# Causal multi-head attention gated by a routed LoRA branch, with residual

A Trainium2 kernel in raw Bass, and a series of changes to it. Each change is traced through the code, then its result is given.

The kernel normalises `x` and walks one static list, `plan`, which every engine reads in the same order and whose `Normed` jobs fill the transposed `xT` halves. Each `Score` step fills a bank of `st` that ScalarE has seeded with the negated row maximum, ScalarE takes two Exps of it, and a later `Value` step accumulates into a bank of `zb`. `RowMax`, `Project`, `ProjectV`, `Sums` and `Out` jobs rotate through the `aux` banks, released by `aux_free`, and the codes of `SCHEDULE` place most of them among the 80 `Score` steps of each pair of heads. GpSimd keeps the column sums and splits weights into high and low halves, while row maxima travel through DRAM to be broadcast into `maxrow`. After the last pair the routed LoRA branch is computed in `ffn_banks`, gated by Silu, multiplied into `acc` and added to `x`; counting semaphores order all of it.

## The inputs

The reference program's inputs, by name, type and shape:

~~~text
L0_attn_x: float32 [1, 2048, 256]
L0_attn_W_K: float32 [16, 128, 256]
L0_attn_W_Q: float32 [16, 128, 256]
L0_attn_W_V: float32 [16, 128, 256]
L0_attn_W_O: float32 [256, 2048]
L0_ffn_W_base: float32 [256, 256]
L0_ffn_b_base: float32 [256]
L0_ffn_router_W: float32 [8, 256]
L0_ffn_A: float32 [8, 16, 256]
L0_ffn_Bw: float32 [8, 256, 16]
~~~

## The kernel

This version passes the check below.

~~~python
from collections import namedtuple
from contextlib import ExitStack
import concourse.bass as bass
from concourse import mybir
ALU = mybir.AluOpType
ACT = mybir.ActivationFunctionType
AX = mybir.AxisListType.X
F32 = mybir.dt.float32
F32R = mybir.dt.float32r
BF16 = mybir.dt.bfloat16
P = 128
TB = 4
BW = TB * P
LAG = 3
PROBS = LAG + 1
SCORE_BANKS = 3
SEED_AHEAD = 2
AUX_BANKS = 3
MASKED = -1.0e10
SCALING = 2.0
EPS = 1e-5
Score = namedtuple("Score", "n head g kt")
Value = namedtuple("Value", "n head g kt")
RowMax = namedtuple("RowMax", "aux head g q c last")
Project = namedtuple("Project", "aux ev which head b")
ProjectV = namedtuple("ProjectV", "aux ev pair b half")
SplitZ = namedtuple("SplitZ", "gi")
Sums = namedtuple("Sums", "aux gi")
Out = namedtuple("Out", "aux gi half")
Normed = namedtuple("Normed", "aux ev c b")
Base = namedtuple("Base", "b")
def number(kinds):
    plan, aux, ev = [], 0, 0
    for kind, args in kinds:
        if kind in (Normed, Project, ProjectV):
            plan.append(kind(aux, ev, *args))
            ev += 1
        elif kind in (RowMax, Sums, Out):
            plan.append(kind(aux, *args))
        else:
            plan.append(kind(*args))
            continue
        aux += 1
    return plan, aux, ev
def row_maxes(head, g, blocks=None):
    return [(RowMax, (head, g, q, c)) for c in (range(g + 1) if blocks is None else blocks) for q in range(TB)]
def mark_last(kinds):
    left = {}
    for kind, args in kinds:
        if kind is RowMax:
            left[args[:2]] = left.get(args[:2], 0) + 1
    whole = {args[:2] for kind, args in kinds if kind is RowMax and args[3] == args[1]}
    marked = []
    for kind, args in kinds:
        if kind is RowMax:
            left[args[:2]] -= 1
            args += (left[args[:2]] == 0 and args[:2] in whole,)
        marked.append((kind, args))
    return marked
def start_jobs(NB):
    kinds = [(Normed, (c, b)) for b in range(NB) for c in range(2)]
    kinds += [(Project, (w, 0, b)) for b in range(2) for w in "kq"] + [(Project, ("q", 0, 2))]
    return kinds + row_maxes(0, 0) + row_maxes(0, 1) + row_maxes(0, 2, (0, 1))
SCHEDULE = (
    "V11 w | w V01 V00 | w | Pk02 Pq03 V10 v z7 s7 | "
    "v o70 | v o71 | M0212 M0222 v Z0 Pk03 | v M0202 S0 M0232 | M0330 M0320 v | M0332 v M0310 | M0311 O00 v M0322 "
    "| v M0302 | "
    "M0312 O01 v M0300 | v | M0323 Pq10 v Z1 Pq11 V21 M0303 | v | M0313 v S1 | M0333 v | v M0331 Pk10 | M0321 v "
    "M0301 | V20 O10 M1010 v | v M1000 M1030 | v M1020 O11 M1100 | v | "
    "M1110 v | v | v M1130 Z2 V30 V31 Pk11 | v | v | M1111 M1121 v Pq12 | v S2 | M1210 M1220 v O20 | v | "
    "M1211 v | v M1101 | v M1200 M1120 | v | M1231 v O21 M1131 | v | M1201 v M1221 M1230 | "
    "v | v | v Z3 | v S3 Pk12 | "
    "O30 v | Pq13 O31 v | M1232 v M1222 Z4 | Pk13 M1212 v | S4 M1300 v M1202 | M1332 M1322 O40 v M1310 | v "
    "M1302 M1312 O41 | v M1321 | "
    "v M1330 | M1303 v | M1323 v Pq20 Z5 Pq21 Pk20 | v S5 M1331 | v | M1311 v M1301 O50 | v | M2010 v M1320 | "
    "v M1333 M1313 | v | M2100 O51 M2020 v | v M2120 | "
    "v M2000 | v | v M2130 M2110 Pk21 Z6 | v S6 | v | M2121 v M2030 | Pq22 O60 v | v | M2131 M2200 v O61 | v "
    "| v | M2111 v M2101 | v M2211 | v | M2221 v | M2201 v M2230 M2220 M2210 M2231 "
)
AFTER_LAST = "w w w z7 s7 o70 o71"
def plan_program(PAIRS, NB):
    steps = [(h, g, kt) for h in range(2 * PAIRS) for g in range(NB) for kt in range(TB * (g + 1))]
    listed = SCHEDULE.split("|")
    tiles, groups = len(steps) // PAIRS, 2 * NB
    assert NB == 4 and len(listed) == tiles
    kinds, values = start_jobs(NB), iter(range(len(steps)))
    def follow(codes, i):
        for code in codes.split():
            what, digits = code[0], tuple(int(digit) for digit in code[1:] if digit.isdigit())
            if what in "wzso" and i == 0:
                continue
            if what in "vw":
                m = next(values)
                kinds.append((Value, (m, *steps[m])))
            elif what in "ZSOzso":
                gi = (i if what.isupper() else i - 1) * groups + digits[0]
                kinds.append(({"Z": SplitZ, "S": Sums, "O": Out}[what.upper()], (gi, *digits[1:])))
            elif what == "V":
                kinds.append((ProjectV, (i, *digits)))
            elif 2 * i + digits[0] < 2 * PAIRS:
                head = 2 * i + digits[0]
                which = (code[1], head) if what == "P" else (head,)
                kinds.append(({"P": Project, "M": RowMax}[what], (*which, *digits[1:])))
    for n, step in enumerate(steps):
        kinds.append((Score, (n, *step)))
        follow(listed[n % tiles], n // tiles)
    follow(AFTER_LAST, PAIRS)
    assert next(values, None) is None
    kinds.insert(kinds.index((Sums, (groups * PAIRS - 1,))), (Base, (0,)))
    return number(mark_last(kinds))
def attention_layer(nc, x, wqk, wv, wo, ffn_w, lora_b, bias, out):
    S, D = x.shape[1], x.shape[2]
    DC = D // P
    NT, NB = S // P, S // BW
    H = wqk.shape[1]
    PAIRS = H // 2
    E = 8
    R = lora_b.shape[0] // E
    FW = D + E + E * R
    SCALE = float(P) ** -0.5
    assert DC == 2 and NT == TB * NB and H % 2 == 0 and E * R == P
    plan, AUX_JOBS, _ = plan_program(PAIRS, NB)
    TILES = 2 * TB * NB * (NB + 1) // 2
    GROUPS = 2 * NB
    with ExitStack() as ctx:
        def sb(name, shape, dt=F32):
            return ctx.enter_context(nc.sbuf_tensor(name, shape, dt))
        def sem(name):
            return ctx.enter_context(nc.semaphore(name))
        xT_hi, xT_lo = (sb(f"xT_{s}", [P, DC, S], F32R) for s in ("hi", "lo"))
        kT_hi, kT_lo = (sb(f"kT_{s}", [P, 6, BW], F32R) for s in ("hi", "lo"))
        qT_hi, qT_lo = (sb(f"qT_{s}", [P, NB, BW], F32R) for s in ("hi", "lo"))
        v_hi, v_lo = (sb(f"v_{s}", [P, NT, 2 * P], F32R) for s in ("hi", "lo"))
        probs = sb("probs", [P, PROBS, BW])
        p_hi, p_lo = (sb(f"p_{s}", [P, PROBS, BW], F32R) for s in ("hi", "lo"))
        z_hi, z_lo = (sb(f"z_{s}", [P, BW], F32R) for s in ("hi", "lo"))
        colsum = sb("colsum", [P, 2, BW])
        partmax = sb("partmax", [P, NB, TB, NB])
        rowmax = sb("rowmax", [P, NB, TB])
        maxrow = sb("maxrow", [P, NB, BW])
        rinv = sb("rinv", [P, 2, TB])
        acc = sb("acc", [P, NT, D])
        wraw = sb("wraw", [P, 3, BW])
        wqk_hi, wqk_lo = (sb(f"wqk_{s}", [P, 2, 2, DC, P], F32R) for s in ("hi", "lo"))
        wv_hi, wv_lo = (sb(f"wv_{s}", [P, DC, 2 * P], F32R) for s in ("hi", "lo"))
        wo_hi, wo_lo = (sb(f"wo_{s}", [P, 2, D], F32R) for s in ("hi", "lo"))
        ident = sb("ident", [P, P])
        ident_bf = sb("ident_bf", [P, P], BF16)
        mask_bf = sb("mask_bf", [P, P], BF16)
        mask_rows = sb("mask_rows", [P, BW])
        zeros = sb("zeros", [P, P])
        wait_slot = sb("wait_slot", [P, AUX_BANKS])
        ones = sb("ones", [P, P])
        ones_r = sb("ones_r", [P, P], F32R)
        stats = sb("stats", [P, NT, 6])
        moments = sb("moments", [P, NT, 2])
        rstd = sb("rstd", [P, 6, NT])
        rank = sb("rank", [P, TB, E])
        route = sb("route", [P, 6, TB, E])
        routed = sb("routed", [P, TB, E * R])
        rT_hi, rT_lo = (sb(f"rT_{s}", [P, TB, P], F32R) for s in ("hi", "lo"))
        gate = sb("gate", [P, 2, TB, D])
        masked_row = gate[:, :, :, :].rearrange("p a t d -> p (a t d)")[:, 0:AUX_BANKS * BW]\
            .rearrange("p (k n) -> p k n", k=AUX_BANKS)
        ps = ctx.enter_context(nc.psum_tensor("ps", [P, 8, BW], F32))
        st = [ps[:, k, :] for k in range(SCORE_BANKS)]
        zb = [ps[:, SCORE_BANKS + k, :] for k in range(2)]
        aux = [ps[:, SCORE_BANKS + 2 + k, :] for k in range(AUX_BANKS)]
        max_dram = nc.dram_tensor("max_dram", (H * NB, BW), F32, kind="Internal").ap()
        x_in = [sem(f"x_in{b}") for b in range(NB)]
        wqk_in, wv_in, wo_in = sem("wqk_in"), sem("wv_in"), sem("wo_in")
        weight_hi = sem("weight_hi")
        wqk_ready, wv_ready, wo_ready = sem("wqk_ready"), sem("wv_ready"), sem("wo_ready")
        consts = sem("consts")
        made = sem("made")
        moments_done = sem("moments_done")
        sqrt_done = sem("sqrt_done")
        normed = sem("normed")
        acc_clear = sem("acc_clear")
        aux_full = sem("aux_full")
        aux_hi = sem("aux_hi")
        aux_free = sem("aux_free")
        max_ready = sem("max_ready")
        max_out = sem("max_out")
        max_spread = [sem(f"max_spread{g}") for g in range(NB)]
        bits_set = sem("bits_set")
        seeded = sem("seeded")
        scores_ready = sem("scores_ready")
        probs_ready = sem("probs_ready")
        hi_ready = sem("hi_ready")
        lo_ready = sem("lo_ready")
        sum_done = sem("sum_done")
        z_full = sem("z_full")
        z_hi_ready, z_lo_ready = sem("z_hi_ready"), sem("z_lo_ready")
        ffn_in = sem("ffn_in")
        ffn_w_ready = sem("ffn_w_ready")
        base_full = sem("base_full")
        routing = sem("routing")
        routed_ready = sem("routed_ready")
        routedT = sem("routedT")
        routedT_hi, routedT_lo = sem("routedT_hi"), sem("routedT_lo")
        lora_done = sem("lora_done")
        gated = sem("gated")
        x_again = [sem(f"x_again{k}") for k in range(2)]
        attended = sem("attended")
        result = sem("result")
        stored = sem("stored")
        def k_slot(head, b):
            return NB + b if head % 2 and b < 2 else b
        scores = [job for job in plan if isinstance(job, Score)]
        def columns(t):
            return P * (t.kt % TB) if t.kt // TB == t.g else 0
        def tiles_until(gi):
            return gi // GROUPS * TILES + sum(TB * (k % NB + 1) for k in range(gi % GROUPS + 1))
        def mm3(dst, w_hi, w_lo, m_hi, m_lo, first=True, last=True, seed=False):
            nc.tensor.matmul(dst, w_hi, m_hi, start=first, stop=False, skip_group_check=seed)
            nc.tensor.matmul(dst, w_hi, m_lo, start=False, stop=False, skip_group_check=seed)
            return nc.tensor.matmul(dst, w_lo, m_hi, start=False, stop=last, skip_group_check=seed)
        def ffn_banks(b):
            return ps[:, TB * (b % 2):TB * (b % 2 + 1), :]
        def routed_T(b):
            return ffn_banks(b + 1)[:, TB - 1, :].rearrange("p (t n) -> p t n", t=TB)
        def f32(ap):
            return ap.bitcast(F32)
        def evacuated(job):
            src = aux[job.aux % AUX_BANKS]
            if isinstance(job, Normed):
                cols = slice(job.b * BW, (job.b + 1) * BW)
                return src, xT_hi[:, job.c, cols], xT_lo[:, job.c, cols]
            if isinstance(job, ProjectV):
                t = TB * job.b + 2 * job.half
                return (src.rearrange("p (t n) -> p t n", t=2), v_hi[:, t:t + 2, :], v_lo[:, t:t + 2, :])
            hi, lo = (qT_hi, qT_lo) if job.which == "q" else (kT_hi, kT_lo)
            slot = job.b if job.which == "q" else k_slot(job.head, job.b)
            return src, hi[:, slot, :], lo[:, slot, :]
        block = ctx.enter_context(nc.Block())
        @block.sync
        def _(sp):
            xt = x[0].rearrange("(b t p) d -> b p t d", p=P, t=TB)
            for b in range(NB):
                sp.dma_start(acc[:, TB * b:TB * (b + 1), :], xt[b]).then_inc(x_in[b], 16)
                if b == 0:
                    sp.dma_start(wraw[:, 0, :], wqk[:, 0, :]).then_inc(wqk_in, 16)
                    sp.dma_start(wraw[:, 1, :], wv[:, 0, :]).then_inc(wv_in, 16)
                    sp.dma_start(wraw[:, 2, :], wo[:, 0, :]).then_inc(wo_in, 16)
            def weights(raw, src, nth, ready, count, arrived):
                sp.wait_ge(ready, count)
                sp.dma_start(wraw[:, raw, :], src[:, nth, :]).then_inc(arrived, 16)
            def ffn_weights():
                sp.wait_ge(wqk_ready, H)
                sp.wait_ge(wv_ready, PAIRS)
                sp.wait_ge(wo_ready, PAIRS)
                for c in range(DC):
                    sp.dma_start(wraw[:, c, 0:FW], ffn_w[:, c, :]).then_inc(ffn_in, 16)
                sp.dma_start(wraw[:, 2, 0:D], lora_b).then_inc(ffn_in, 16)
                sp.dma_start(wraw[:, 2, D:2 * D], bias.partition_broadcast(P)).then_inc(ffn_in, 16)
            blocks = 0
            for job in plan:
                if isinstance(job, RowMax) and job.last:
                    blocks += 1
                    row = max_dram[job.head * NB + job.g]
                    sp.wait_ge(max_ready, blocks)
                    sp.dma_start(row.rearrange("(p t) -> p t", t=TB), rowmax[:, job.g, :]).then_inc(max_out, 16)
                    sp.wait_ge(max_out, 16 * blocks)
                    if job.head:
                        sp.wait_ge(seeded, tiles_until((job.head - 1) * NB + job.g))
                    sp.dma_start(maxrow[:, job.g, :], row.partition_broadcast(P)).then_inc(max_spread[job.g], 16)
                if not isinstance(job, Score):
                    continue
                i, at, last = job.n // TILES, job.n % TILES, job.n // TILES == PAIRS - 1
                if at == 0:
                    weights(0, wqk, 2 * i + 1, wqk_ready, 2 * i + 1, wqk_in)
                if at == 1 and not last:
                    weights(1, wv, i + 1, wv_ready, i + 1, wv_in)
                if at == 10 and not last:
                    weights(2, wo, i + 1, wo_ready, i + 1, wo_in)
                if at == 12 and not last:
                    weights(0, wqk, 2 * i + 2, wqk_ready, 2 * i + 2, wqk_in)
                if at == 12 and last:
                    ffn_weights()
            out_t = out[0].rearrange("(b t p) d -> b p t d", p=P, t=TB)
            sp.wait_ge(lo_ready, PAIRS * TILES)
            sp.wait_ge(sum_done, PAIRS * TILES)
            for b in range(NB):
                k = b % 2
                if b >= 2:
                    sp.wait_ge(result, b - 1)
                sp.dma_start(probs[:, 2 * k:2 * k + 2, :].rearrange("p a (t d) -> p (a t) d", d=D), xt[b])\
                  .then_inc(x_again[k], 16)
                if b:
                    sp.wait_ge(result, b)
                    sp.dma_start(out_t[b - 1], acc[:, TB * (b - 1):TB * b, :]).then_inc(stored, 16)
            sp.wait_ge(result, NB)
            sp.dma_start(out_t[NB - 1], acc[:, TB * (NB - 1):, :]).then_inc(stored, 16)
            sp.wait_ge(stored, 16 * NB)
        @block.gpsimd
        def _(pool):
            def split_weights(raw, hi, lo, arrived, count, nth, ready):
                pool.wait_ge(arrived, count)
                nc.gpsimd.tensor_tensor(hi, raw, zeros[:, 0:1].broadcast_to([P, raw.shape[-1]]), ALU.add)\
                  .then_inc(weight_hi, 1)
                pool.wait_ge(weight_hi, nth)
                nc.gpsimd.tensor_tensor(lo, raw, f32(hi), ALU.subtract).then_inc(ready, 1)
            def flat(t):
                return t.rearrange("p a b -> p (a b)") if len(t.shape) == 3 else t.rearrange("p a b c -> p (a b c)")
            nc.gpsimd.memset(ident[:, :], 0.0).then_inc(made, 1)
            nc.gpsimd.memset(ident_bf[:, :], 0.0).then_inc(made, 1)
            nc.gpsimd.memset(mask_bf[:, :], 0.0).then_inc(made, 1)
            nc.gpsimd.memset(mask_rows[:, :], 0.0).then_inc(made, 1)
            nc.gpsimd.memset(zeros[:, :], 0.0)
            nc.gpsimd.memset(ones[:, :], 1.0).then_inc(made, 1)
            for e in range(E):
                nc.gpsimd.memset(rank[:, :, e:e + 1], float(E - e))
            pool.wait_ge(made, 5)
            diagonal = dict(compare_op=ALU.not_equal, base=0, pattern=[[-1, P]], channel_multiplier=1)
            nc.gpsimd.affine_select(out=ident[:, :], in_=ident[:, :], fill=1.0, **diagonal)
            nc.gpsimd.affine_select(out=ident_bf[:, :], in_=ident_bf[:, :], fill=1.0, **diagonal)
            nc.gpsimd.affine_select(out=mask_bf[:, :], in_=mask_bf[:, :], compare_op=ALU.is_ge, fill=MASKED,
                                    base=0, pattern=[[1, P]], channel_multiplier=-1)
            nc.gpsimd.affine_select(out=mask_rows[:, BW - P:], in_=mask_rows[:, BW - P:], compare_op=ALU.is_ge,
                                    fill=MASKED, base=0, pattern=[[-1, P]], channel_multiplier=1)
            nc.gpsimd.tensor_copy(ones_r[:, :], ones[:, :]).then_inc(consts, 1)
            split_weights(wraw[:, 0, :], flat(wqk_hi[:, 0]), flat(wqk_lo[:, 0]), wqk_in, 16, 1, wqk_ready)
            split_weights(wraw[:, 1, :], flat(wv_hi[:, :, :]), flat(wv_lo[:, :, :]), wv_in, 16, 2, wv_ready)
            normed_jobs = sum(isinstance(job, Normed) for job in plan)
            pool.wait_ge(aux_full, normed_jobs)
            nc.gpsimd.memset(acc[:, :, :], 0.0).then_inc(acc_clear, 1)
            his = 2
            for job in plan:
                if not isinstance(job, Score):
                    continue
                n, c0 = job.n, columns(job)
                gi = job.head * NB + job.g
                total, tile = colsum[:, gi % 2, :], probs[:, n % PROBS, :]
                pool.wait_ge(probs_ready, n + 1)
                if job.kt == 0:
                    if job.g == 0:
                        nc.gpsimd.tensor_tensor(total[:, 0:P], tile[:, 0:P], zeros[:, :], ALU.add)
                elif job.kt == 1:
                    before = probs[:, (n - 1) % PROBS, :]
                    nc.gpsimd.tensor_tensor(total[:, c0:], before[:, c0:], tile[:, c0:], ALU.add)\
                      .then_inc(sum_done, 2)
                else:
                    pool.wait_ge(sum_done, n)
                    nc.gpsimd.tensor_tensor(total[:, c0:], total[:, c0:], tile[:, c0:], ALU.add)\
                      .then_inc(sum_done, 1)
                i, at, last = n // TILES, n % TILES, n // TILES == PAIRS - 1
                if at == 6:
                    split_weights(wraw[:, 2, :], flat(wo_hi[:, :, :]), flat(wo_lo[:, :, :]),
                                  wo_in, 16 * (i + 1), his + 1, wo_ready)
                    his += 1
                if at == 8:
                    split_weights(wraw[:, 0, :], flat(wqk_hi[:, 1]), flat(wqk_lo[:, 1]),
                                  wqk_in, 16 * (2 * i + 2), his + 1, wqk_ready)
                    his += 1
                if last:
                    for k, (step, raw, w_hi, w_lo) in enumerate((
                            (6, wraw[:, 0, 0:FW], flat(wqk_hi[:, 0])[:, 0:FW], flat(wqk_lo[:, 0])[:, 0:FW]),
                            (10, wraw[:, 2, 0:D], wv_hi[:, 0, :], wv_lo[:, 0, :]),
                            (14, wraw[:, 2, D:2 * D], wv_hi[:, 1, :], wv_lo[:, 1, :]),
                            (18, wraw[:, 1, 0:FW], flat(wqk_hi[:, 1])[:, 0:FW], flat(wqk_lo[:, 1])[:, 0:FW]))):
                        if at == TILES // 2 + step:
                            split_weights(raw, w_hi, w_lo, ffn_in, 64, his + 1, ffn_w_ready)
                            his += 1
                if at == TILES // 2 + 6 and not last:
                    split_weights(wraw[:, 0, :], flat(wqk_hi[:, 0]), flat(wqk_lo[:, 0]),
                                  wqk_in, 16 * (2 * i + 3), his + 1, wqk_ready)
                    his += 1
                if at == TILES // 2 + 14 and not last:
                    split_weights(wraw[:, 1, :], flat(wv_hi[:, :, :]), flat(wv_lo[:, :, :]),
                                  wv_in, 16 * (i + 2), his + 1, wv_ready)
                    his += 1
        @block.scalar
        def _(act):
            act.wait_ge(moments_done, 1)
            nc.scalar.activation(rstd[:, 1, :], rstd[:, 0, :], ACT.Sqrt).then_inc(sqrt_done, 1)
            def seed(job):
                if job.n >= SCORE_BANKS:
                    act.wait_ge(hi_ready, job.n - SCORE_BANKS + 1)
                if job.kt == 0:
                    act.wait_ge(max_spread[job.g], 16 * (job.head + 1))
                q = columns(job) // P
                nc.scalar.activation(st[job.n % SCORE_BANKS].rearrange("p (t n) -> p t n", t=TB)[:, q:, :],
                                     maxrow[:, job.g, :].rearrange("p (n t) -> p t n", t=TB)[:, q:, :],
                                     ACT.Copy, scale=-1.0).then_inc(seeded, 1)
            for job in plan:
                if isinstance(job, (Normed, Project, ProjectV)):
                    src, hi, _ = evacuated(job)
                    act.wait_ge(aux_full, job.aux + 1)
                    nc.scalar.activation(hi, src, ACT.Copy).then_inc(aux_hi, 1)
                elif isinstance(job, Score):
                    n, c0 = job.n, columns(job)
                    k = n % PROBS
                    if n == 0:
                        act.wait_ge(bits_set, 1)
                        for ahead in scores[:SEED_AHEAD]:
                            seed(ahead)
                    act.wait_ge(scores_ready, n + 1)
                    if n >= PROBS:
                        act.wait_ge(sum_done, n - PROBS + 1)
                    src = st[n % SCORE_BANKS][:, c0:]
                    nc.scalar.activation(probs[:, k, c0:], src, ACT.Exp, scale=SCALE).then_inc(probs_ready, 1)
                    nc.scalar.activation(p_hi[:, k, c0:], src, ACT.Exp, scale=SCALE).then_inc(hi_ready, 1)
                    if n + SEED_AHEAD < len(scores):
                        seed(scores[n + SEED_AHEAD])
                elif isinstance(job, SplitZ):
                    act.wait_ge(z_full, job.gi + 1)
                    nc.scalar.activation(z_hi[:, :], zb[job.gi % 2], ACT.Copy).then_inc(z_hi_ready, 1)
            for b in range(NB):
                act.wait_ge(routedT, b + 1)
                nc.scalar.activation(rT_hi[:, :, :], routed_T(b), ACT.Copy).then_inc(routedT_hi, 1)
                act.wait_ge(lora_done, b + 1)
                if b >= 2:
                    act.wait_ge(attended, b - 1)
                nc.scalar.activation(gate[:, b % 2, :, :], ffn_banks(b)[:, :, 0:D], ACT.Silu).then_inc(gated, 1)
        @block.vector
        def _(dve):
            for b in range(NB):
                dve.wait_ge(x_in[b], 16)
                for t in range(TB * b, TB * (b + 1)):
                    op = nc.vector.bn_stats(stats[:, t, :], acc[:, t, :])
            op.then_inc(normed, 1)
            dve.wait_ge(normed, 1)
            for t in range(NT):
                op = nc.vector.bn_aggr(moments[:, t, :], stats[:, t, :])
            op.then_inc(normed, 1)
            dve.wait_ge(normed, 2)
            nc.vector.tensor_scalar(rstd[:, 0, :], moments[:, :, 1], EPS, None, ALU.add).then_inc(moments_done, 1)
            dve.wait_ge(sqrt_done, 1)
            r, v = rstd[:, 2, :], rstd[:, 0, :]
            nc.vector.reciprocal(r, rstd[:, 1, :]).then_inc(normed, 1)
            dve.wait_ge(normed, 3)
            nc.vector.tensor_tensor(rstd[:, 3, :], r, r, ALU.mult).then_inc(normed, 1)
            dve.wait_ge(normed, 4)
            nc.vector.scalar_tensor_tensor(rstd[:, 4, :], rstd[:, 3, :], -0.5, v, ALU.mult, ALU.mult)\
              .then_inc(normed, 1)
            dve.wait_ge(normed, 5)
            nc.vector.scalar_tensor_tensor(rstd[:, 5, :], rstd[:, 4, :], 1.5, r, ALU.add, ALU.mult)\
              .then_inc(normed, 1)
            dve.wait_ge(normed, 6)
            for t in range(NT):
                nc.vector.tensor_scalar(acc[:, t, :], acc[:, t, :], moments[:, t, 0:1], rstd[:, 5, t:t + 1],
                                        ALU.subtract, ALU.mult).then_inc(normed, 1)
            dve.wait_ge(consts, 1)
            def lo_part(n, c0):
                k = n % PROBS
                dve.wait_ge(hi_ready, n + 1)
                nc.vector.tensor_tensor(p_lo[:, k, c0:], probs[:, k, c0:], f32(p_hi[:, k, c0:]), ALU.subtract)\
                  .then_inc(lo_ready, 1)
            sums_aux = {job.gi: job.aux for job in plan if isinstance(job, Sums)}
            waiting = []
            for job in plan:
                if isinstance(job, (Normed, Project, ProjectV)):
                    src, hi, lo = evacuated(job)
                    dve.wait_ge(aux_hi, job.ev + 1)
                    nc.vector.tensor_tensor(lo, src, f32(hi), ALU.subtract).then_inc(aux_free, 1)
                elif isinstance(job, RowMax):
                    src = aux[job.aux % AUX_BANKS]
                    dst = partmax[:, job.g, job.q, job.c:job.c + 1]
                    dve.wait_ge(aux_full, job.aux + 1)
                    if job.c < job.g:
                        nc.vector.reduce_max(dst, src, axis=AX).then_inc(aux_free, 1)
                    else:
                        w = P * (job.q + 1)
                        k = job.aux % AUX_BANKS
                        nc.vector.memset(wait_slot[:, k:k + 1], 0.0)
                        nc.vector.tensor_tensor_reduce(
                            out=masked_row[:, k, 0:w], in0=src[:, 0:w], in1=mask_rows[:, BW - w:], scale=1.0,
                            scalar=-3.0e38, op0=ALU.add, op1=ALU.max, accum_out=dst).then_inc(aux_free, 1)
                    if job.last:
                        dve.wait_ge(aux_free, job.aux + 1)
                        nc.vector.reduce_max(rowmax[:, job.g, :], partmax[:, job.g, :, 0:job.g + 1],
                                             axis=AX).then_inc(max_ready, 1)
                elif isinstance(job, Score):
                    if waiting:
                        lo_part(*waiting.pop(0))
                    waiting.append((job.n, columns(job)))
                elif isinstance(job, Value):
                    while waiting and waiting[0][0] <= job.n:
                        lo_part(*waiting.pop(0))
                elif isinstance(job, SplitZ):
                    dve.wait_ge(z_hi_ready, job.gi + 1)
                    nc.vector.tensor_tensor(z_lo[:, :], zb[job.gi % 2], f32(z_hi[:, :]), ALU.subtract)\
                      .then_inc(z_lo_ready, 1)
                elif isinstance(job, Sums):
                    dve.wait_ge(aux_full, job.aux + 1)
                    nc.vector.reciprocal(rinv[:, job.gi % 2, :], aux[job.aux % AUX_BANKS][:, 0:TB])\
                      .then_inc(aux_free, 1)
                elif isinstance(job, Out):
                    dve.wait_ge(aux_full, job.aux + 1)
                    if job.half == 0:
                        dve.wait_ge(aux_free, sums_aux[job.gi] + 1)
                    if job.gi == 0:
                        dve.wait_ge(acc_clear, 1)
                    for k in range(2):
                        q = 2 * job.half + k
                        dst = acc[:, TB * (job.gi % NB) + q, :]
                        op = nc.vector.scalar_tensor_tensor(
                            dst, aux[job.aux % AUX_BANKS][:, k * D:(k + 1) * D],
                            rinv[:, job.gi % 2, q:q + 1], dst, ALU.mult, ALU.add)
                    op.then_inc(aux_free, 1)
            def bcast(ap, k):
                return ap[:, :, None].broadcast_to([P, TB, k])
            def route_block(b):
                dve.wait_ge(base_full, b + 1)
                banks, step = ffn_banks(b), 5 * b
                logits = banks[:, :, D:D + E]
                def chain(op):
                    nonlocal step
                    step += 1
                    op.then_inc(routing, 1)
                    dve.wait_ge(routing, step)
                chain(nc.vector.reduce_max(route[:, 0, :, 0], logits, axis=AX))
                chain(nc.vector.tensor_tensor(route[:, 1], logits, bcast(route[:, 0, :, 0], E), ALU.is_equal))
                chain(nc.vector.tensor_tensor(route[:, 2], route[:, 1], rank[:, :, :], ALU.mult))
                chain(nc.vector.reduce_max(route[:, 3, :, 0], route[:, 2], axis=AX))
                chain(nc.vector.tensor_tensor(route[:, 4], route[:, 2], bcast(route[:, 3, :, 0], E), ALU.is_equal))
                for t in range(TB):
                    op = nc.vector.scalar_tensor_tensor(
                        routed[:, t, :].rearrange("p (e r) -> p e r", e=E),
                        banks[:, t, D + E:FW].rearrange("p (e r) -> p e r", e=E), SCALING,
                        route[:, 4, t, :][:, :, None].broadcast_to([P, E, R]), ALU.mult, ALU.mult)
                op.then_inc(routed_ready, 1)
            route_block(0)
            for b in range(NB):
                dve.wait_ge(routedT_hi, b + 1)
                nc.vector.tensor_tensor(rT_lo[:, :, :], routed_T(b), f32(rT_hi[:, :, :]), ALU.subtract)\
                  .then_inc(routedT_lo, 1)
                if b + 1 < NB:
                    route_block(b + 1)
                dve.wait_ge(gated, b + 1)
                k, a = b % 2, acc[:, TB * b:TB * (b + 1), :]
                dve.wait_ge(aux_free, AUX_JOBS)
                nc.vector.tensor_tensor(a, a, gate[:, k, :, :], ALU.mult).then_inc(attended, 1)
                dve.wait_ge(attended, b + 1)
                dve.wait_ge(x_again[k], 16 * (b // 2 + 1))
                nc.vector.tensor_tensor(a, a, probs[:, 2 * k:2 * k + 2, :].rearrange("p a (t d) -> p (a t) d", d=D),
                                        ALU.add).then_inc(result, 1)
        @block.tensor
        def _(pe):
            pe.wait_ge(consts, 1)
            for bank in st:
                for q in range(TB):
                    op = nc.tensor.matmul(bank[:, q * P:(q + 1) * P], ones_r[:, :], ones_r[:, :], start=q == 0,
                                          stop=True, skip_group_check=True)
            op.then_inc(bits_set, 1)
            def base(b, tiles):
                for t in tiles:
                    tok = TB * b + t
                    tile = slice(tok * P, (tok + 1) * P)
                    for c in range(DC):
                        w_hi, w_lo = (w[:, c].rearrange("p a b c -> p (a b c)")[:, 0:FW] for w in (wqk_hi, wqk_lo))
                        op = mm3(ffn_banks(b)[:, t, 0:FW], xT_hi[:, c, tile], xT_lo[:, c, tile], w_hi, w_lo,
                                 c == 0, c == DC - 1)
                    for w in (wv_hi, wv_lo):
                        op = nc.tensor.matmul(ffn_banks(b)[:, t, 0:D], ones_r[0:1, :], w[0:1, 1, :],
                                              start=False, stop=True, skip_group_check=True)
                if t == TB - 1:
                    op.then_inc(base_full, 1)
            made = {}
            for job in plan:
                if hasattr(job, "aux"):
                    dst = aux[job.aux % AUX_BANKS]
                    if job.aux >= AUX_BANKS:
                        pe.wait_ge(aux_free, job.aux - AUX_BANKS + 1)
                if isinstance(job, Normed):
                    for t in range(TB):
                        tok = TB * job.b + t
                        pe.wait_ge(normed, 6 + tok + 1)
                        op = nc.tensor.transpose(dst[:, t * P:(t + 1) * P],
                                                 acc[:, tok, job.c * P:(job.c + 1) * P], ident[:, :])
                    op.then_inc(aux_full, 1)
                    made["x", job.b] = job.aux
                elif isinstance(job, Project):
                    pe.wait_ge(wqk_ready, job.head + 1)
                    if job.head == 0:
                        pe.wait_ge(aux_free, made["x", job.b] + 1)
                    w, par = "qk".index(job.which), job.head % 2
                    cols = slice(job.b * BW, (job.b + 1) * BW)
                    for c in range(DC):
                        op = mm3(dst, wqk_hi[:, par, w, c, :], wqk_lo[:, par, w, c, :],
                                 xT_hi[:, c, cols], xT_lo[:, c, cols], c == 0, c == DC - 1)
                    op.then_inc(aux_full, 1)
                    made[job.which, job.head, job.b] = job.aux
                elif isinstance(job, ProjectV):
                    pe.wait_ge(wv_ready, job.pair + 1)
                    for t in range(2):
                        tok = TB * job.b + 2 * job.half + t
                        tile = slice(tok * P, (tok + 1) * P)
                        for c in range(DC):
                            op = mm3(dst[:, t * 2 * P:(t + 1) * 2 * P], xT_hi[:, c, tile], xT_lo[:, c, tile],
                                     wv_hi[:, c, :], wv_lo[:, c, :], c == 0, c == DC - 1)
                    op.then_inc(aux_full, 1)
                    made["v", job.pair, job.b] = job.aux
                elif isinstance(job, RowMax):
                    if (job.head, job.g, job.c) not in made:
                        made[job.head, job.g, job.c] = job.aux
                        pe.wait_ge(aux_free, max(made["q", job.head, job.g], made["k", job.head, job.c]) + 1)
                    w = P * (job.q + 1) if job.c == job.g else BW
                    nc.tensor.matmul(dst[:, 0:w], qT_hi[:, job.g, job.q * P:(job.q + 1) * P],
                                     kT_hi[:, k_slot(job.head, job.c), 0:w], start=True, stop=True)\
                      .then_inc(aux_full, 1)
                elif isinstance(job, Score):
                    n, c0 = job.n, columns(job)
                    pe.wait_ge(seeded, n + 1)
                    dst = st[n % SCORE_BANKS][:, c0:]
                    slot, tile = k_slot(job.head, job.kt // TB), slice(P * (job.kt % TB), P * (job.kt % TB + 1))
                    op = mm3(dst, kT_hi[:, slot, tile], kT_lo[:, slot, tile], qT_hi[:, job.g, c0:],
                             qT_lo[:, job.g, c0:], False, True, seed=True)
                    if job.kt // TB == job.g:
                        op = nc.tensor.matmul(dst[:, 0:P], ident_bf[:, :], mask_bf[:, :], start=False, stop=True,
                                              skip_group_check=True)
                    op.then_inc(scores_ready, 1)
                elif isinstance(job, Value):
                    n, c0 = job.n, columns(job)
                    gi, k = job.head * NB + job.g, n % PROBS
                    if job.head % 2 == 0 and job.kt == TB * job.g:
                        pe.wait_ge(aux_free, made["v", job.head // 2, job.kt // TB] + 1)
                    pe.wait_ge(lo_ready, n + 1)
                    dst = zb[gi % 2][:, c0:]
                    cols = slice(P * (job.head % 2), P * (job.head % 2 + 1))
                    op = mm3(dst, v_hi[:, job.kt, cols], v_lo[:, job.kt, cols], p_hi[:, k, c0:],
                             p_lo[:, k, c0:], job.kt == 0, job.kt == TB * (job.g + 1) - 1)
                    if job.kt == TB * (job.g + 1) - 1:
                        op.then_inc(z_full, 1)
                elif isinstance(job, Base):
                    pe.wait_ge(ffn_w_ready, DC + 2)
                    pe.wait_ge(hi_ready, PAIRS * TILES)
                    base(job.b, range(TB))
                elif isinstance(job, Sums):
                    pe.wait_ge(sum_done, tiles_until(job.gi))
                    for q in range(TB):
                        op = nc.tensor.matmul(dst[:, q:q + 1], colsum[:, job.gi % 2, q * P:(q + 1) * P],
                                              ones[:, 0:1], start=True, stop=True)
                    op.then_inc(aux_full, 1)
                elif isinstance(job, Out):
                    pe.wait_ge(wo_ready, job.gi // GROUPS + 1)
                    pe.wait_ge(z_lo_ready, job.gi + 1)
                    for k in range(2):
                        tile = slice((2 * job.half + k) * P, (2 * job.half + k + 1) * P)
                        op = mm3(dst[:, k * D:(k + 1) * D], z_hi[:, tile], z_lo[:, tile],
                                 wo_hi[:, job.gi % GROUPS // NB, :], wo_lo[:, job.gi % GROUPS // NB, :])
                    op.then_inc(aux_full, 1)
            pe.wait_ge(aux_free, AUX_JOBS)
            for b in range(NB):
                if b:
                    pe.wait_ge(gated, b)
                if b + 1 < NB:
                    base(b + 1, (0, 1))
                pe.wait_ge(routed_ready, b + 1)
                for t in range(TB):
                    op = nc.tensor.transpose(routed_T(b)[:, t, :], routed[:, t, :], ident[:, :])
                op.then_inc(routedT, 1)
                if b + 1 < NB:
                    base(b + 1, (2,))
                pe.wait_ge(routedT_lo, b + 1)
                for t in range(TB):
                    dst = ffn_banks(b)[:, t, 0:D]
                    for k, (a, w) in enumerate(((rT_hi, wv_hi), (rT_hi, wv_lo), (rT_lo, wv_hi))):
                        op = nc.tensor.matmul(dst, a[:, t, :], w[:, 0, :], start=False, stop=k == 2,
                                              skip_group_check=True)
                op.then_inc(lora_done, 1)
                if b + 1 < NB:
                    base(b + 1, (3,))
def kernel(L0_attn_x, L0_attn_W_K, L0_attn_W_Q, L0_attn_W_V, L0_attn_W_O, L0_ffn_W_base, L0_ffn_b_base,
           L0_ffn_router_W, L0_ffn_A, L0_ffn_Bw):
    import numpy as np
    import concourse.bacc as bacc
    from concourse.bass_utils import run_bass_kernel_spmd
    f = np.ascontiguousarray
    x = f(np.asarray(L0_attn_x))
    H, Dh, D = L0_attn_W_Q.shape
    DC = D // 128
    def chunked(w):
        w = np.asarray(w)
        w = w.reshape(w.shape[:-1] + (DC, 128))
        return np.moveaxis(w, (-1, -2), (0, -2))
    wqk = f(np.stack([chunked(L0_attn_W_Q), chunked(L0_attn_W_K)], axis=2)).reshape(128, H, 2 * DC * Dh)
    wv = chunked(np.asarray(L0_attn_W_V).reshape(H // 2, 2 * Dh, D))
    wv = f(wv).reshape(128, H // 2, DC * 2 * Dh)
    wo = f(np.asarray(L0_attn_W_O).reshape(D, H, Dh).transpose(2, 1, 0)).reshape(Dh, H // 2, 2 * D)
    E, R, _ = L0_ffn_A.shape
    ffn_w = np.concatenate([np.asarray(L0_ffn_W_base), np.asarray(L0_ffn_router_W),
                            np.asarray(L0_ffn_A).reshape(E * R, D)], axis=0)
    ffn_w = f(chunked(ffn_w))
    lora_b = f(np.asarray(L0_ffn_Bw).transpose(0, 2, 1)).reshape(E * R, D)
    arrays = {"x": x, "wqk": wqk, "wv": wv, "wo": wo, "ffn_w": ffn_w, "lora_b": lora_b,
              "bias": f(np.asarray(L0_ffn_b_base))}
    nc = bacc.Bacc("TRN2", target_bir_lowering=False, num_devices=1)
    args = [nc.dram_tensor(f"{n}_dram", a.shape, mybir.dt.from_np(a.dtype), kind="ExternalInput").ap()
            for n, a in arrays.items()]
    out = nc.dram_tensor("out_dram", x.shape, mybir.dt.from_np(x.dtype), kind="ExternalOutput").ap()
    attention_layer(nc, *args, out)
    r = run_bass_kernel_spmd(nc, [{f"{n}_dram": a for n, a in arrays.items()}], core_ids=[0])
    return r.results[0]["out_dram"]
~~~

## The check

Each version is built for the chip and then run in the instruction-level simulator with its race detector on. The run must end, and the outputs must be finite and agree with the reference within bounds. A version can fail by a data race (a PSUM bank conflict among them), a semaphore race, a deadlock, NaN or inf, wrong values, a read of memory that it has not written, or a refusal by the build. The simulator fills memory that was never written with NaN and refuses most reads of bytes that still belong to an earlier tile.

## Change 1, to the kernel above

~~~diff
--- before.py
+++ after.py
@@ -62,20 +62,16 @@
     kinds += [(Project, (w, 0, b)) for b in range(2) for w in "kq"] + [(Project, ("q", 0, 2))]
     return kinds + row_maxes(0, 0) + row_maxes(0, 1) + row_maxes(0, 2, (0, 1))
 SCHEDULE = (
-    "V11 w | w V01 V00 | w | Pk02 Pq03 V10 v z7 s7 | "
-    "v o70 | v o71 | M0212 M0222 v Z0 Pk03 | v M0202 S0 M0232 | M0330 M0320 v | M0332 v M0310 | M0311 O00 v M0322 "
-    "| v M0302 | "
-    "M0312 O01 v M0300 | v | M0323 Pq10 v Z1 Pq11 V21 M0303 | v | M0313 v S1 | M0333 v | v M0331 Pk10 | M0321 v "
-    "M0301 | V20 O10 M1010 v | v M1000 M1030 | v M1020 O11 M1100 | v | "
-    "M1110 v | v | v M1130 Z2 V30 V31 Pk11 | v | v | M1111 M1121 v Pq12 | v S2 | M1210 M1220 v O20 | v | "
-    "M1211 v | v M1101 | v M1200 M1120 | v | M1231 v O21 M1131 | v | M1201 v M1221 M1230 | "
-    "v | v | v Z3 | v S3 Pk12 | "
-    "O30 v | Pq13 O31 v | M1232 v M1222 Z4 | Pk13 M1212 v | S4 M1300 v M1202 | M1332 M1322 O40 v M1310 | v "
-    "M1302 M1312 O41 | v M1321 | "
-    "v M1330 | M1303 v | M1323 v Pq20 Z5 Pq21 Pk20 | v S5 M1331 | v | M1311 v M1301 O50 | v | M2010 v M1320 | "
-    "v M1333 M1313 | v | M2100 O51 M2020 v | v M2120 | "
-    "v M2000 | v | v M2130 M2110 Pk21 Z6 | v S6 | v | M2121 v M2030 | Pq22 O60 v | v | M2131 M2200 v O61 | v "
-    "| v | M2111 v M2101 | v M2211 | v | M2221 v | M2201 v M2230 M2220 M2210 M2231 "
+    "V00 w Pq03 V01 w w z7 | | Pk02 | s7 Pk03 v V11 | o70 v M0222 | M0212 o71 v M0202 M0232 v | V21 S0 Z0 | v V10 "
+    "| v M0311 O00 v v M0303 | O01 M0300 | M0321 | M0301 v | M0313 v | v M0302 v | M0330 M0323 Pq10 | v Pq11 S1 "
+    "Z1 M0322 v | M0312 | M0332 M0310 v | O10 Pk10 M0320 v M0331 v M0333 | | v V31 | Pk11 V20 v v M1030 | | M1100 "
+    "v M1120 v | | O11 v M1111 S2 v | M1010 | v v M1000 | M1020 M1130 Pq12 | Z2 v v | V30 M1230 v | M1110 | O20 v "
+    "| v v M1200 | M1210 v | Pk12 | v M1101 | M1131 M1121 v M1231 | v | M1202 v | v M1201 | Pq13 O21 v | M1211 "
+    "M1212 v Z3 | S3 v | M1332 O30 M1322 v M1222 v O31 | v M1221 | M1312 M1232 Z4 v M1220 | S4 M1310 | Pk13 v v "
+    "M1330 | M1311 | v | O40 v v O41 | M1320 M1301 | M1321 M1303 v v | M1333 Pq21 | v M1300 Pk20 Z5 | v v M1313 "
+    "M1331 | M1323 v | S5 M2100 M1302 | v v | Pk21 M2130 Pq20 | O50 v | v M2010 M2000 v | | v M2120 Pq22 | M2110 "
+    "v O51 | M2210 M2131 v | v | M2220 M2020 v | v M2211 Z6 v | v M2231 S6 M2201 | O60 | M2221 M2111 v | v M2101 "
+    "M2030 | v | v | v v | O61 | M2230 v v | M2200 M2121 "
 )
 AFTER_LAST = "w w w z7 s7 o70 o71"
 def plan_program(PAIRS, NB):
~~~

The `SCHEDULE` string is rewritten, so the same kinds of jobs take new places among the `Score` steps. Two things are to be checked: whether each `Value` n still stands in `plan` before `Score` n + `PROBS`, which reuses its slot of `p_hi` and `p_lo`, and whether each `Project` and `ProjectV` stands after the last reader of the `kT`, `qT` or `v` data it overwrites.

Scores n and n + 4 share slot `n % PROBS`. ScalarE rewrites `p_hi` for Score n + 4 after that score's `scores_ready`, and `p_lo` follows `hi_ready`. The Trainium skill's PSUM page says matmuls start and complete in program order, so a `Value` ahead of that Score has finished. With slots counted from 0, the `v` total by slot s is never below s − 2: 4 by slot 6, 17 by 19, 56 by 58, 77 by 79. The `w` codes in slot 0 supply Values 77 to 79. Value s − 3 therefore precedes Score s + 1.

`Pk12` stands in slot 35 behind Score 35, the even head's last reader of `kT` slot 2; `Pk13`, in 48, follows Score 39. `Pq10` to `Pq13` (14, 15, 28, 41) follow query groups ending at 3, 11, 23, 39. `Pq20`, `Pq21`, `Pq22` (60, 54, 64) follow 43, 51, 63. Matching `RowMax` readers stand earlier. When `V00` opens a pair, only Values of `kt` 13 to 15 are outstanding; `V31` and `V30` replace those tiles in slots 20 and 30. Evacuations wait for `aux_full`, so they follow every earlier read.

Verdict: it passes the check.

Result: the version passed the check.

## Change 2, to the kernel above

~~~diff
--- before.py
+++ after.py
@@ -162,6 +162,7 @@
         gate = sb("gate", [P, 2, TB, D])
         masked_row = gate[:, :, :, :].rearrange("p a t d -> p (a t d)")[:, 0:AUX_BANKS * BW]\
             .rearrange("p (k n) -> p k n", k=AUX_BANKS)
+        scaled = gate[:, 1, TB - 2:, :]
         ps = ctx.enter_context(nc.psum_tensor("ps", [P, 8, BW], F32))
         st = [ps[:, k, :] for k in range(SCORE_BANKS)]
         zb = [ps[:, SCORE_BANKS + k, :] for k in range(2)]
@@ -176,7 +177,8 @@
         moments_done = sem("moments_done")
         sqrt_done = sem("sqrt_done")
         normed = sem("normed")
-        acc_clear = sem("acc_clear")
+        out_scaled = sem("out_scaled")
+        out_added = sem("out_added")
         aux_full = sem("aux_full")
         aux_hi = sem("aux_hi")
         aux_free = sem("aux_free")
@@ -208,6 +210,9 @@
         def k_slot(head, b):
             return NB + b if head % 2 and b < 2 else b
         scores = [job for job in plan if isinstance(job, Score)]
+        SLOTS = 2
+        def tiles_out(job):
+            return job.gi * TB + 2 * job.half
         def columns(t):
             return P * (t.kt % TB) if t.kt // TB == t.g else 0
         def tiles_until(gi):
@@ -324,9 +329,14 @@
             split_weights(wraw[:, 1, :], flat(wv_hi[:, :, :]), flat(wv_lo[:, :, :]), wv_in, 16, 2, wv_ready)
             normed_jobs = sum(isinstance(job, Normed) for job in plan)
             pool.wait_ge(aux_full, normed_jobs)
-            nc.gpsimd.memset(acc[:, :, :], 0.0).then_inc(acc_clear, 1)
+            nc.gpsimd.memset(acc[:, :, :], 0.0).then_inc(out_added, SLOTS)
             his = 2
             for job in plan:
+                if isinstance(job, Out):
+                    for k in range(2):
+                        pool.wait_ge(out_scaled, tiles_out(job) + k + 1)
+                        dst = acc[:, TB * (job.gi % NB) + 2 * job.half + k, :]
+                        nc.gpsimd.tensor_tensor(dst, dst, scaled[:, k, :], ALU.add).then_inc(out_added, 1)
                 if not isinstance(job, Score):
                     continue
                 n, c0 = job.n, columns(job)
@@ -383,6 +393,7 @@
                 nc.scalar.activation(st[job.n % SCORE_BANKS].rearrange("p (t n) -> p t n", t=TB)[:, q:, :],
                                      maxrow[:, job.g, :].rearrange("p (n t) -> p t n", t=TB)[:, q:, :],
                                      ACT.Copy, scale=-1.0).then_inc(seeded, 1)
+            sums_aux = {job.gi: job.aux for job in plan if isinstance(job, Sums)}
             for job in plan:
                 if isinstance(job, (Normed, Project, ProjectV)):
                     src, hi, _ = evacuated(job)
@@ -403,6 +414,16 @@
                     nc.scalar.activation(p_hi[:, k, c0:], src, ACT.Exp, scale=SCALE).then_inc(hi_ready, 1)
                     if n + SEED_AHEAD < len(scores):
                         seed(scores[n + SEED_AHEAD])
+                elif isinstance(job, Out):
+                    act.wait_ge(aux_full, job.aux + 1)
+                    if job.half == 0:
+                        act.wait_ge(aux_free, sums_aux[job.gi] + 1)
+                    for k in range(2):
+                        act.wait_ge(out_added, tiles_out(job) + k + 1)
+                        q = 2 * job.half + k
+                        nc.scalar.activation(scaled[:, k, :], aux[job.aux % AUX_BANKS][:, k * D:(k + 1) * D],
+                                             ACT.Copy, scale=rinv[:, job.gi % 2, q:q + 1])\
+                          .then_inc(out_scaled, 1)
                 elif isinstance(job, SplitZ):
                     act.wait_ge(z_full, job.gi + 1)
                     nc.scalar.activation(z_hi[:, :], zb[job.gi % 2], ACT.Copy).then_inc(z_hi_ready, 1)
@@ -410,6 +431,8 @@
                 act.wait_ge(routedT, b + 1)
                 nc.scalar.activation(rT_hi[:, :, :], routed_T(b), ACT.Copy).then_inc(routedT_hi, 1)
                 act.wait_ge(lora_done, b + 1)
+                if b == 1:
+                    act.wait_ge(out_added, SLOTS + TB * GROUPS * PAIRS)
                 if b >= 2:
                     act.wait_ge(attended, b - 1)
                 nc.scalar.activation(gate[:, b % 2, :, :], ffn_banks(b)[:, :, 0:D], ACT.Silu).then_inc(gated, 1)
@@ -447,7 +470,6 @@
                 dve.wait_ge(hi_ready, n + 1)
                 nc.vector.tensor_tensor(p_lo[:, k, c0:], probs[:, k, c0:], f32(p_hi[:, k, c0:]), ALU.subtract)\
                   .then_inc(lo_ready, 1)
-            sums_aux = {job.gi: job.aux for job in plan if isinstance(job, Sums)}
             waiting = []
             for job in plan:
                 if isinstance(job, (Normed, Project, ProjectV)):
@@ -487,18 +509,9 @@
                     nc.vector.reciprocal(rinv[:, job.gi % 2, :], aux[job.aux % AUX_BANKS][:, 0:TB])\
                       .then_inc(aux_free, 1)
                 elif isinstance(job, Out):
-                    dve.wait_ge(aux_full, job.aux + 1)
-                    if job.half == 0:
-                        dve.wait_ge(aux_free, sums_aux[job.gi] + 1)
-                    if job.gi == 0:
-                        dve.wait_ge(acc_clear, 1)
-                    for k in range(2):
-                        q = 2 * job.half + k
-                        dst = acc[:, TB * (job.gi % NB) + q, :]
-                        op = nc.vector.scalar_tensor_tensor(
-                            dst, aux[job.aux % AUX_BANKS][:, k * D:(k + 1) * D],
-                            rinv[:, job.gi % 2, q:q + 1], dst, ALU.mult, ALU.add)
-                    op.then_inc(aux_free, 1)
+                    dve.wait_ge(out_scaled, tiles_out(job) + 2)
+                    nc.vector.memset(wait_slot[:, job.aux % AUX_BANKS:job.aux % AUX_BANKS + 1], 0.0)\
+                      .then_inc(aux_free, 1)
             def bcast(ap, k):
                 return ap[:, :, None].broadcast_to([P, TB, k])
             def route_block(b):
@@ -530,7 +543,7 @@
                     route_block(b + 1)
                 dve.wait_ge(gated, b + 1)
                 k, a = b % 2, acc[:, TB * b:TB * (b + 1), :]
-                dve.wait_ge(aux_free, AUX_JOBS)
+                dve.wait_ge(out_added, SLOTS + TB * (GROUPS * (PAIRS - 1) + NB + b + 1))
                 nc.vector.tensor_tensor(a, a, gate[:, k, :, :], ALU.mult).then_inc(attended, 1)
                 dve.wait_ge(attended, b + 1)
                 dve.wait_ge(x_again[k], 16 * (b // 2 + 1))
~~~

The evacuation of `Out` moves from the vector engine to ScalarE, which scales into `scaled`, and GpSimd, which adds into `acc`. Two things are to be checked: whether the counts of `out_scaled` and `out_added` keep each `scaled` slot until its add has read it, and whether `scaled` shares no bytes of `gate` with `masked_row` or a Silu output while it is in use.

The memset of `acc` raises `out_added` by `SLOTS`, 2, and each add raises it by 1. `Out` jobs stand in `plan` in rising `gi` and `half`, so the activations number j = `tiles_out(job) + k`, and slot `k` is the parity of j. Activation j waits for `out_added >= j + 1`, which needs adds 0 to j − 2. Add j − 2 is the one that read this slot before. Add j waits for `out_scaled >= j + 1`. The vector engine raises `aux_free` only after `out_scaled` shows both activations, so the `aux` bank and `rinv` stay until read.

`gate` has 2 * 4 * 256 = 2048 floats per partition. `masked_row` takes 3 * 512, offsets 0 to 1535; `scaled` is `gate[:, 1, 2:, :]`, offsets 1536 to 2047. Silu for `b` 0 writes 0 to 1023. Silu for `b` 1 writes 1024 to 2047, but waits for `SLOTS + TB * GROUPS * PAIRS`, the memset plus every add. `lora_done` follows `pe.wait_ge(aux_free, AUX_JOBS)`, so `masked_row` is finished too.

Verdict: it passes the check.

Result: the version passed the check.

## Change 3, on top of change 1

~~~diff
--- before.py
+++ after.py
@@ -13,9 +13,9 @@
 BW = TB * P
 LAG = 3
 PROBS = LAG + 1
-SCORE_BANKS = 3
+SCORE_BANKS = 2
 SEED_AHEAD = 2
-AUX_BANKS = 3
+AUX_BANKS = 4
 MASKED = -1.0e10
 SCALING = 2.0
 EPS = 1e-5
~~~

`SCORE_BANKS` goes from 3 to 2 and `AUX_BANKS` from 3 to 4, which moves `zb` to banks 2 and 3. Two things are to be checked: whether `seed` writes a bank of `st` only after both Exp reads of its previous score, and whether `Base` writes `ffn_banks(0)` only after every reader of the banks in it, `zb` included, has finished.

With two banks, score n + 2 returns to bank n % 2. `seed` for it waits for `hi_ready >= n + 1`, raised by the second Exp of score n. ScalarE's queue is strict FIFO, so the first Exp has read the bank as well, and `st` is safe.

`zb[1]` is now `ps[:, 3, :]`, and `ffn_banks(0)` is `ps[:, 0:4, :]`. `GROUPS` is 8, so the last group, `PAIRS * GROUPS - 1`, is odd and ends in bank 3. `AFTER_LAST` gives three Values, `z7`, then `Base` inserted ahead of `s7`. The last Value raises `z_full`; ScalarE's `SplitZ` then reads `zb[1]` into `z_hi`.

`Base` waits for `ffn_w_ready` and for `hi_ready >= PAIRS * TILES`. The last Exp lies before that `SplitZ` on ScalarE, so the count says nothing of the Copy. The tensor engine first waits on this group's `z_lo_ready` at `Out`, behind `Base`. Bank 2 is covered by the previous group's `Out`. For `t` 3, `base` therefore writes bank 3 unordered with the Copy's read, a collision the Trainium skill's PSUM page calls a hardware error.

Verdict: it fails with a data race.

Result: the version failed with a data race.

~~~text
PsumBankConflict: PSUM bank conflict (core 0): PE WRITE(ps) and the earlier Activation READ(ps) both use PSUM bank 3, partitions 0-31, and nothing orders them: the earlier instruction is Activation instruction #2185 and engine PE is only synchronized with Activation instructions through #2184. Two engines may not access one 2048-byte PSUM bank within the same 32-partition quadrant at the same time, reads included and whether or not their bytes overlap (here partitions 0-127 on Activation and 0-127 on PE): the bank is one single-ported RAM per partition and the hardware does not arbitrate. On trn2 the NEFF runs to completion and NRT reports TRAINIUM_NC_ERROR_TYPE_PSUM_COLLISION (NRT_EXEC_COMPLETED_WITH_ERR, code 1004), a colliding read can return corrupted data and a colliding Activation or DVE write is mostly dropped; measured for every pairing of a PE write, an Activation read or write and a DVE read or write in one block, clean across quadrants and across banks. Order the two with a semaphore wait, or put them on different banks. (neuron-cc's scheduler fences such pairs, in a pass concourse does not run; Tile serializes the accesses to each PSUM bank.)
[cut]
~~~

## Change 4, on top of change 2

~~~diff
--- before.py
+++ after.py
@@ -14,7 +14,6 @@
 LAG = 3
 PROBS = LAG + 1
 SCORE_BANKS = 3
-SEED_AHEAD = 2
 AUX_BANKS = 3
 MASKED = -1.0e10
 SCALING = 2.0
@@ -404,7 +403,7 @@
                     k = n % PROBS
                     if n == 0:
                         act.wait_ge(bits_set, 1)
-                        for ahead in scores[:SEED_AHEAD]:
+                        for ahead in scores[:SCORE_BANKS]:
                             seed(ahead)
                     act.wait_ge(scores_ready, n + 1)
                     if n >= PROBS:
@@ -412,8 +411,8 @@
                     src = st[n % SCORE_BANKS][:, c0:]
                     nc.scalar.activation(probs[:, k, c0:], src, ACT.Exp, scale=SCALE).then_inc(probs_ready, 1)
                     nc.scalar.activation(p_hi[:, k, c0:], src, ACT.Exp, scale=SCALE).then_inc(hi_ready, 1)
-                    if n + SEED_AHEAD < len(scores):
-                        seed(scores[n + SEED_AHEAD])
+                    if n + SCORE_BANKS < len(scores):
+                        seed(scores[n + SCORE_BANKS])
                 elif isinstance(job, Out):
                     act.wait_ge(aux_full, job.aux + 1)
                     if job.half == 0:
~~~

`SEED_AHEAD` is removed, and ScalarE now seeds `SCORE_BANKS` scores ahead, both at the start and in the loop. Two things are to be checked: whether the seed of score n + 3 enters its bank of `st` only after both Exp reads of score n, and whether the `max_spread` that a seed awaits can arrive without any later ScalarE instruction.

The initial loop seeds scores 0, 1 and 2 into banks 0, 1 and 2 after `bits_set`. Behind both Exps of score n, the loop seeds score n + 3, which returns to bank n % 3. `seed` there waits for `hi_ready >= job.n - SCORE_BANKS + 1`, that is n + 1, raised by the second Exp; ScalarE's queue is FIFO, so the first has read too. Each score is seeded once, in order, and its matmuls wait for `seeded`.

A group's first seed now stands behind the Score three before it. With slots counted from 0, those for groups starting at 12, 24, 40, 44, 52 and 64 stand at 9, 21, 37, 41, 49 and 61. The last `RowMax` of each stands in slot 7, 19, 22, 37, 48 and 60; in slot 37 it follows the seed of another group only. For the next head's first two groups, slots 69 and 75 precede Scores 77 and 81; `start_jobs` serves pair 0. SP's `seeded` wait counts seeds through the previous head's same group. All these inputs precede the waiting seed.

Verdict: it passes the check.

Result: the version passed the check.

## Change 5, on top of change 2

~~~diff
--- before.py
+++ after.py
@@ -404,7 +404,7 @@
                     k = n % PROBS
                     if n == 0:
                         act.wait_ge(bits_set, 1)
-                        for ahead in scores[:SEED_AHEAD]:
+                        for ahead in scores[:SCORE_BANKS]:
                             seed(ahead)
                     act.wait_ge(scores_ready, n + 1)
                     if n >= PROBS:
~~~

The initial loop of seeds on ScalarE covers `scores[:SCORE_BANKS]`, while the loop over `plan` still seeds score n + `SEED_AHEAD`. Two things are to be checked: whether each score's bank of `st` is seeded exactly once before its matmuls, and whether `seeded` reaching n + 1 still means that the seed of score n has been written.

Scores 0, 1 and 2 belong to banks 0, 1 and 2, and the initial loop now seeds all three. The loop over `plan` still runs `seed(scores[n + SEED_AHEAD])`, which at n = 0 is score 2 again. Both seeds write `st[2]` from column 256, since `kt` is 2. For the second one `job.n` is below `SCORE_BANKS`, so `hi_ready` is not awaited, and `kt` is not 0, so neither is `max_spread`. The wait in between, `scores_ready >= 1`, rests on Score 0, which needed `seeded >= 1`, the seed of score 0. No wait covers the completion of score 2's first seed, so the two writes of the same bytes are unordered.

The count breaks as well: `seeded` reaches 4 with only scores 0 to 2 seeded, so Score 3 can start before its own seed. That comes later, since the repeated seed is issued right behind score 0's Exps. Equal bytes would leave the same values in either order. However, `seeded >= 3` already released Score 2's matmuls, and the repeat can overwrite or collide with them.

Verdict: it fails with a data race.

Result: the version failed with a data race.

~~~text
RaceCondition: Single-core race (core 0)
WRITE(ps) without proper synchronization with prior op WRITE(ps) which is Activation instruction #17, but this WRITE is only synchronized with Activation instructions through #15.
Prior Instruction I-2923 : ACT Activation out=[dt.float32@ps_set+1280:[[4096, 128], [1, 256]]] in=[dt.float32@maxrow_set+2:[[2048, 128], [1, 2], [4, 128]], 0, -1, 0] func=ActivationFunctionType.Copy  update:S[seeded]++1
Current Instruction I-2927 : ACT Activation out=[dt.float32@ps_set+1280:[[4096, 128], [1, 256]]] in=[dt.float32@maxrow_set+2:[[2048, 128], [1, 2], [4, 128]], 0, -1, 0] func=ActivationFunctionType.Copy  update:S[seeded]++1
~~~

## Change 6, on top of change 1

~~~diff
--- before.py
+++ after.py
@@ -62,16 +62,16 @@
     kinds += [(Project, (w, 0, b)) for b in range(2) for w in "kq"] + [(Project, ("q", 0, 2))]
     return kinds + row_maxes(0, 0) + row_maxes(0, 1) + row_maxes(0, 2, (0, 1))
 SCHEDULE = (
-    "V00 w Pq03 V01 w w z7 | | Pk02 | s7 Pk03 v V11 | o70 v M0222 | M0212 o71 v M0202 M0232 v | V21 S0 Z0 | v V10 "
-    "| v M0311 O00 v v M0303 | O01 M0300 | M0321 | M0301 v | M0313 v | v M0302 v | M0330 M0323 Pq10 | v Pq11 S1 "
-    "Z1 M0322 v | M0312 | M0332 M0310 v | O10 Pk10 M0320 v M0331 v M0333 | | v V31 | Pk11 V20 v v M1030 | | M1100 "
-    "v M1120 v | | O11 v M1111 S2 v | M1010 | v v M1000 | M1020 M1130 Pq12 | Z2 v v | V30 M1230 v | M1110 | O20 v "
-    "| v v M1200 | M1210 v | Pk12 | v M1101 | M1131 M1121 v M1231 | v | M1202 v | v M1201 | Pq13 O21 v | M1211 "
-    "M1212 v Z3 | S3 v | M1332 O30 M1322 v M1222 v O31 | v M1221 | M1312 M1232 Z4 v M1220 | S4 M1310 | Pk13 v v "
-    "M1330 | M1311 | v | O40 v v O41 | M1320 M1301 | M1321 M1303 v v | M1333 Pq21 | v M1300 Pk20 Z5 | v v M1313 "
-    "M1331 | M1323 v | S5 M2100 M1302 | v v | Pk21 M2130 Pq20 | O50 v | v M2010 M2000 v | | v M2120 Pq22 | M2110 "
-    "v O51 | M2210 M2131 v | v | M2220 M2020 v | v M2211 Z6 v | v M2231 S6 M2201 | O60 | M2221 M2111 v | v M2101 "
-    "M2030 | v | v | v v | O61 | M2230 v v | M2200 M2121 "
+    "Pq03 V00 w V10 w | V01 w M0311 | z7 Pk02 | v s7 | o70 v M0330 M0232 o71 | M0300 M0212 v v M0202 | M0222 S0 "
+    "M0332 v | v M0310 V11 | M0301 M0331 | v Z0 Pk03 M0320 | v M0322 | v M0302 M0321 O00 O01 v v | M0323 | M0333 "
+    "v S1 | M0312 v M0313 Z1 | Pk10 M0303 v | Pq11 v | Pk11 v | Pq10 M1100 v | V21 M1010 M1110 | V20 v | O10 "
+    "M1020 v v | O11 | v | v | M1000 v v | M1030 Z2 Pq12 | v | V31 v V30 M1131 M1121 | v v | | M1111 v M1211 S2 "
+    "M1210 v M1120 | O20 v | O21 | v | v M1130 M1230 Pk12 | v M1231 v | M1201 M1101 M1222 | v | M1232 v | v v | v "
+    "M1220 Z3 | M1200 S3 v | M1202 O30 | O31 v | v M1221 | M1212 Pk13 v Z4 | v | S4 v Pq13 v | Pk20 v M1323 M1303 "
+    "M1301 | M1322 | O40 v v | M1332 | v O41 M1330 | M1310 M1331 Pq20 v Z5 Pq21 v M1300 | M1333 v M1321 S5 | "
+    "M2120 M1313 v M1320 M1311 M1312 | M1302 v | M2130 O50 Pk21 | v | v M2111 | v | v | v | v M2000 | v O51 | v "
+    "M2030 Z6 v | S6 Pq22 | M2131 v | M2201 v | M2221 v O60 | v | M2210 v | M2231 M2020 v v M2010 | M2230 M2220 | "
+    "v O61 M2101 | v | M2121 M2110 v v | | M2200 M2211 v M2100 "
 )
 AFTER_LAST = "w w w z7 s7 o70 o71"
 def plan_program(PAIRS, NB):
~~~

The `SCHEDULE` string is replaced by another order of jobs among the `Score` steps. Two things are to be checked: whether each `ProjectV` stands after the last `Value` of the earlier pair that reads the `v_hi` and `v_lo` tiles it replaces, and whether each group's last `RowMax` stands early enough for `max_spread` to arrive without work that ScalarE does after the waiting `seed`.

Slots are counted from 0. The 77 `v` codes end in slot 79, and a later pair opens with `w` twice in slot 0 and once in slot 1. At its slot 0, only Values 77 to 79 of the pair before remain, the odd head's `kt` 13 to 15. `V00`, `V10`, `V01` and `V11`, in slots 0, 0, 1 and 7, replace tiles 0 to 7, last read by Values 64 to 71. `V21` and `V20` stand in 19 and 20; `V31` and `V30`, which replace tiles 12 to 15, stand in 28. Matmuls complete in program order and evacuation waits for `aux_full`, so the old tiles have been read.

A group's first seed stands behind the Score two before the group: 10, 22, 38, 42, 50 and 62 for groups starting at 12, 24, 40, 44, 52 and 64. Their last `RowMax` codes, `M0222`, `M0303`, `M1030`, `M1101`, `M1212` and `M1302`, stand in 6, 15, 26, 37, 46 and 57. The next head's first two groups end with `M2010` in 73 and `M2100` in 79, before Scores 78 and 82. The evacuations these need are already ahead of the seed on ScalarE.

Verdict: it passes the check.

Result: the version passed the check.

## Change 7, on top of change 4

~~~diff
--- before.py
+++ after.py
@@ -14,6 +14,7 @@
 LAG = 3
 PROBS = LAG + 1
 SCORE_BANKS = 3
+SEED_AHEAD = 2
 AUX_BANKS = 3
 MASKED = -1.0e10
 SCALING = 2.0
@@ -403,7 +404,7 @@
                     k = n % PROBS
                     if n == 0:
                         act.wait_ge(bits_set, 1)
-                        for ahead in scores[:SCORE_BANKS]:
+                        for ahead in scores[:SEED_AHEAD]:
                             seed(ahead)
                     act.wait_ge(scores_ready, n + 1)
                     if n >= PROBS:
~~~

`SEED_AHEAD` returns with the value 2 for the initial loop of seeds, while the loop over `plan` still seeds score n + `SCORE_BANKS`. Two things are to be checked: whether every score from 0 to the last has its bank of `st` seeded once, and whether `seeded` reaches n + 1 for every `Score`, and only after the seed of that score.

The initial loop seeds scores 0 and 1. The loop over `plan` seeds score n + 3 behind Score n, so it covers scores 3, 4 and on to the last. Score 2 is in neither loop. Its columns of `st[2]` hold what the `bits_set` matmuls left, and its own matmuls add to that.

Let N be `len(scores)`, which is 80 * `PAIRS`. The seeds number 2 + (N − 3) = N − 1, and after the seed of score j, for j from 3, `seeded` stands at j. Score n from 2 on waits for n + 1 and so passes only on the seed of score n + 1. Score N − 2 still passes, on the seed issued behind Score N − 4. Score N − 1 waits for `seeded >= N`.

No seed is left, since `n + SCORE_BANKS < len(scores)` is false from N − 3 on. The tensor engine stops. ScalarE waits for `scores_ready >= N` from those matmuls, and the vector engine's `lo_part` waits for `hi_ready >= N` from ScalarE. Nothing can raise `seeded` again, and score 2's wrong shift never reaches a comparison.

Verdict: it deadlocks.

Result: the version deadlocked.

~~~text
DeadlockException: Deadlock detected!
simulate(): machine quiescent with 49 timeline(s) still parked — deadlock:
  core 0 I-11955: parked on SemWait { wait: SyncWait { sync_type: semaphore, id: 131, ant_name: Some("hi_ready"), wait_mode: sem_ge_imm, wait_value: Some(640), wait_reg: None }, receive_overhead_ns: 7 }
  core 0 I-11957: parked on DeviceAcquire { device: Engine { engine: DVE, component: WAIT_STAGE }, role: OTHER, parts: DeviceParts { mask: 65535, mode: 0 } }
  core 0 I-11959: parked on DeviceAcquire { device: Engine { engine: DVE, component: WAIT_STAGE }, role: OTHER, parts: DeviceParts { mask: 65535, mode: 0 } }
  core 0 I-11961: parked on DeviceAcquire { device: Engine { engine: DVE, component: WAIT_STAGE }, role: OTHER, parts: DeviceParts { mask: 65535, mode: 0 } }
[cut]
~~~
